# Causal ALiBi attention, then layer norm and a routed LoRA feed-forward layer

A Trainium2 kernel in raw Bass, and a series of changes to it. Each change is traced through the code, then its result is given.

The kernel projects queries, keys and values from normalised inputs, splits queries and keys into bf16 parts, and runs attention on 16 pairs of one early and one late unit of four heads. In step k the tensor engine computes row-maximum slots for pair k in PSUM banks 0 to 2, scores for pair k-1 in banks 3 to 6 and probability-value products in bank 7. VectorE reduces the slots, GpSimd splits each unit's negated maxima into three bf16 parts, and the sync queue's `max_rows` places them in rows 106 to 108 of `q_op`, so that the score matmul subtracts the maximum. ScalarE takes exponentials and copies outputs, which travel through DRAM to be normalised before the output projection and the feed-forward part. Counting semaphores order the engines; inside hardware loops most waits add a stride per iteration through `at_loop`.

## The inputs

The reference program's inputs, by name, type and shape:

~~~text
L0_attn_hidden_states: float32 [2, 1024, 512]
L0_attn_Wqkv: float32 [512, 544]
L0_attn_Wo: float32 [512, 512]
L0_ffn_W_base: float32 [512, 512]
L0_ffn_b_base: float32 [512]
L0_ffn_W_gate: float32 [8, 512]
L0_ffn_A: float32 [8, 16, 512]
L0_ffn_B: float32 [8, 512, 16]
~~~

## The kernel

This version passes the check below. Parts that the changes do not touch are left out, as marked.

~~~python
from contextlib import ExitStack
import concourse.bass as bass
from concourse import mybir
F32 = mybir.dt.float32
BF16 = mybir.dt.bfloat16
U32 = mybir.dt.uint32
ALU = mybir.AluOpType
ACT = mybir.ActivationFunctionType
AX_X = mybir.AxisListType.X
P = 128
B, S, D = 2, 1024, 512
H, DH = 32, 16
E, R = 8, 16
KC = D // P
CH = 512
QT = CH // P
NCH = B * S // CH
UH = 4
PAIRS = H // UH // 2
NB = 2 * PAIRS
NK = B * NB
NU = 2 * NK
PARTS = ((0, 0), (0, 1), (0, 2), (1, 0), (1, 1), (2, 0))
ROW_ALIBI = len(PARTS) * DH
N_ALIBI = 10
ROW_MAX = ROW_ALIBI + N_ALIBI
ROWS = ROW_MAX + 3
N_STAIR = P // DH - 1
STAIR_ROWS = ROWS + N_STAIR
QSCALE = DH ** -0.5
EPS = 1e-5
VW = 32
TURN_AFTER = 3
LAG = 2
XW = E * R + E
NT = B * S // P
LINKS_PER_TILE = 16
class Chain:
    def __init__(self, eng, sem):
        self.eng, self.sem, self.n, self.i, self.per = eng, sem, 0, None, 0
    def link(self, ins, plain_next=False):
        ins.then_inc(self.sem, 1)
        self.n += 1
        self.eng.wait_ge(self.sem, self.n if self.i is None else self.n + self.i * self.per)
        if plain_next:
            self.eng.nop(nofuse=True)
    def enter(self, i, per):
        self.i, self.per, self.first = i, per, self.n
    def leave(self, times):
        assert self.n - self.first == self.per
        self.n, self.i = self.first + times * self.per, None
def max_slots(late):
    out = []
    for t in range(QT):
        if late:
            out += [("full", late, t, (j,)) for j in range(UH)]
        per = 2 if t < 2 else 1
        out += [("diag", late, t, tuple(range(j, j + per))) for j in range(0, UH, per)]
    return out
EARLY_SLOTS = len(max_slots(0))
SLOTS = max_slots(0) + max_slots(1)
TURN = [EARLY_SLOTS + TURN_AFTER, len(SLOTS) + 1]
SLOTS.insert(TURN[0], ("turn", 0, None, None))
SLOTS.insert(TURN[1], ("turn", 1, None, None))
NSL = len(SLOTS)
NSB = 3
TILES = [(0, t, P * t) for t in range(QT)] + [(1, t, max(0, P * (t - QT))) for t in range(2 * QT)]
NTI = len(TILES)
DIAGS = 2 * QT
HALVES = [2 if CH - off > 256 else 1 for _, _, off in TILES]
SC0 = [sum(HALVES[:n]) for n in range(NTI + 1)]
NSC = SC0[NTI]
def pe_order(k):
    work = []
    for n, (late, t, off) in enumerate(TILES):
        w = CH - off
        if 1 <= k <= NK:
            work.append((UH // HALVES[n] * w, ("scores", k - 1, (n, 0))))
        m, v = (k - 1, n - LAG) if n >= LAG else (k - 2, n - LAG + NTI)
        if 0 <= m < NK:
            work.append((UH * (CH - TILES[v][2]), ("values", m, v)))
        if 1 <= k <= NK and HALVES[n] == 2:
            work.append((UH // 2 * w, ("scores", k - 1, (n, 1))))
        if k == NK + 1 and n == LAG - 1:
            break
    slots = [("slot", k, r) for r in range(NSL)] if k < NK else []
    total = sum(w for w, _ in work)
    cost = [slot_time(slot) for slot in SLOTS] if slots else []
    out, done, put = [], 0, 0
    for w, piece in work:
        while put < len(slots) - 1 and sum(cost[:put + 1]) <= SLOTS_AHEAD * CH + sum(cost) * done / total:
            out.append(slots[put])
            put += 1
        done += w
        out.append(piece)
    return out + slots[put:]
def slot_time(slot):
    kind, _, t, js = slot
    return P if kind == "turn" else CH if kind == "full" else len(js) * (P * (t + 1) + CH // 8)
OUT_AMONG = [(0, 0), (1, 0), (2, 0), (3, 0), (9, 0), (9, 1), (10, 0), (11, 0)]
TURN_AT = 8
def early_slots():
    out, r = {}, 0
    for (c, m), n in EARLY_COUNTS.items():
        out[c, m] = range(r, r + n)
        r += n
    assert r == NSL
    return out
EARLY_COUNTS = {(2, 0): 4, (2, 1): 4, (2, 2): 4, (2, 3): 6, (2, 4): 6, (3, 0): 5, (3, 1): 4, (3, 2): 4, (3, 3): 4, (3, 4): 1}
RING = [(c, m) if m != "v" else (c - 1, 5) for c in range(NCH) for m in ([0, "v", 1, 2, 3, 4] if c else range(5))] + [(NCH - 1, 5)]
SLOTS_AHEAD = 2.0
assert NSC % 2 == 0 and NSL % NSB == 0 and NTI % 4 == 0
def build(nc, x, wqkv, wo, wb, ag, lora, bias, ident_in, future_in, kmask_in, kalibi_in, qalibi_in, stair_in, iota_in, out):
    with ExitStack() as ctx:
        def sb(name, shape, dt=F32):
            return ctx.enter_context(nc.sbuf_tensor(name, shape, dt))
        def sem(name):
            return ctx.enter_context(nc.semaphore(name))
        q_dram = nc.dram_tensor("q_dram", (NCH, 3, D, CH), BF16, kind="Internal").ap()
        o_dram = nc.dram_tensor("o_dram", (NU, P, CH), F32, kind="Internal").ap()
        sum_dram = nc.dram_tensor("sum_dram", (NU, UH, CH), F32, kind="Internal").ap()
        rcp_dram = nc.dram_tensor("rcp_dram", (NU, UH, CH), F32, kind="Internal").ap()
        AR = PAIRS * CH
        arena = sb("arena", [P, 2 * AR * 2 + H * CH])
        q_op = arena[:, 4 * AR:4 * AR + H * CH].bitcast(BF16)
        q_op_pairs = q_op[:, :].rearrange("p (l g n) -> p l g n", g=PAIRS, l=2)
        def heads_of(c):
            return arena[:, c * 2 * AR:c * 2 * AR + AR].rearrange("p (g q) -> p g q", g=PAIRS)
        def rcps_of(c):
            return arena[:, c * 2 * AR + AR:(c + 1) * 2 * AR].rearrange("p (g q) -> p g q", g=PAIRS)
        work = sb("work", [P, 4 * UH * CH])
        probs = work[:, :].rearrange("p (r j q) -> p r j q", r=4, j=UH)
        xnT = work[:, 0:2 * KC * CH].rearrange("p (r k q) -> p r k q", r=2, k=KC)
        q4 = work[:, 4096:4096 + 2 * CH].rearrange("p (r q) -> p r q", r=2)
        qpart = work[:, 5120:5120 + 6 * CH].bitcast(BF16).rearrange("p (r a q) -> p r a q", r=4, a=3)
        k_tmp = sb("k_tmp", [P, 3 * CH + 3 * CH // 2])
        def x2_of(c):
            at = k_tmp[:, 0:QT * D] if c == 0 else work[:, (c - 1) * QT * D:c * QT * D]
            return at.rearrange("p (n d) -> p n d", d=D)
        x_sb = sb("x_sb", [P, 2, QT, D])
        k_op = sb("k_op", [P, B, S], BF16)
# ... lines 142 to 161 left out
        newt = sb("newt", [P, QT])
        negm = sb("negm", [P, 2, 2, UH * QT])
        m_t = sb("m_t", [UH * QT, 2, P])
        m_rest = sb("m_rest", [UH * QT, P])
        m_part = sb("m_part", [UH * QT, 2, 3, P], BF16)
        o_sb = sb("o_sb", [P, 2, CH])
        sums = sb("sums", [P, 2 * P])
# ... lines 169 to 177 left out
        psum = ctx.enter_context(nc.psum_tensor("psum", [P, 8, 512], F32))
# ... lines 179 to 188 left out
        xn_ready = sem("xn_ready")
        turned = sem("turned")
        xnT_ready = sem("xnT_ready")
        proj_full = sem("proj_full")
        proj_free = sem("proj_free")
        q_hi_ready = sem("q_hi_ready")
        q_split = sem("q_split")
        q_stored = sem("q_stored")
        vt_full = sem("vt_full")
        v_ready = sem("v_ready")
        k_ready = sem("k_ready")
        dve_chain = sem("dve_chain")
        q_loaded = sem("q_loaded")
        slot_full = sem("slot_full")
        slot_free = sem("slot_free")
        max_late = sem("max_late")
        pool_chain = sem("pool_chain")
        m_split = sem("m_split")
        m_loaded = sem("m_loaded")
        s_full = sem("s_full")
        exp_done = sem("exp_done")
        diag_done = sem("diag_done")
        pv_done = sem("pv_done")
        o_copied = sem("o_copied")
        o_stored = sem("o_stored")
        sums_in = sem("sums_in")
        rcp_ready = sem("rcp_ready")
        rcp_stored = sem("rcp_stored")
        heads_in = [sem(f"heads_in{c}") for c in range(NCH)]
        x2_in = [sem(f"x2_in{c}") for c in range(NCH)]
        att_ready = sem("att_ready")
        y_full = sem("y_full")
        x1_ready = sem("x1_ready")
        var2_ready = sem("var2_ready")
        ln2_done = sem("ln2_done")
        guess2 = sem("guess2")
        xn2_ready = sem("xn2_ready")
# ... lines 226 to 241 left out
        def at_loop(base, i, per):
            return base if i is None else base + i * per
        def unit_col(u, j, i):
            g, s = (u % (2 * NB)) // 4, (u // 2) % 2
            return at_loop((((PAIRS * (u % 2) + g) * 2 + s) * UH + j) * CH, i, 2 * UH * CH)
        @block.sync
        def _(sp):
# ... lines 249 to 254 left out
            for b in range(B):
                sp.dma_start(k_op[ROW_ALIBI:STAIR_ROWS, b, :], kalibi_in).then_inc(c_in, 16)
            sp.dma_start(q_op[ROW_ALIBI:ROW_MAX, :], qalibi_in).then_inc(c_in, 16)
            for a in range(2):
                sp.dma_start(q_op[ROWS:STAIR_ROWS, a * H * CH:(a + 1) * H * CH], stair_in).then_inc(c_in, 16)
            sp.dma_start(iota[:], iota_in).then_inc(c_in, 16)
            for c in (2, 3):
                sp.wait_ge(turned, QT * (c - 1))
                sp.dma_start(x_sb[:, c % 2], x_rows[c]).then_inc(x_in[c % 2], 16)
            def load_queries(c):
                sp.wait_ge(q_loaded, 16 * 6 * c)
                sp.wait_ge(q_stored, 16 * 4 * (c + 1))
                for n, (a, _) in enumerate(PARTS):
                    sp.dma_start(q_op_pairs[DH * n:DH * (n + 1), c % 2].rearrange("d g (h q) -> d (g h) q", q=CH),
                                 q_dram[c, a].rearrange("(h d) q -> d h q", d=DH)).then_inc(q_loaded, 16)
            def load_pair(g, i=None):
                sp.wait_ge(q_loaded, at_loop(16 * 12 * (1 + g), i, 16 * 12))
                plain_next()
                sp.wait_ge(s_full, at_loop(NSC * 2 * (g + 1), i, 2 * NSC))
                plain_next()
                gi = at_loop(g, i, 1)
                for late in range(2):
                    for n, (a, _) in enumerate(PARTS):
                        sp.dma_start(q_op_pairs[DH * n:DH * (n + 1), late, bass.ds(gi, 1)].rearrange("d g (h q) -> d (g h) q", q=CH),
                                     q_dram[NCH // 2 + late, a, bass.ds(gi * P, P)].rearrange("(h d) q -> d h q", d=DH)
                                     ).then_inc(q_loaded, 16)
            def plain_next():
                sp.nop(nofuse=True)
            def store_unit(u, i=None):
                uu = at_loop(u, i, 4)
                sp.wait_ge(o_copied, at_loop(u + 1, i, 4))
                plain_next()
                if u:
                    sp.wait_ge(o_stored, at_loop(32 * u, i, 128))
                    plain_next()
                sp.dma_start(o_dram[bass.ds(uu, 1)].rearrange("u p q -> (u p) q"), o_sb[:, u % 2]).then_inc(o_stored, 16)
                ones = DH * (1 - (u // 2) % 2)
                sp.dma_start(sum_dram[bass.ds(uu, 1)].rearrange("u j q -> (u j) q"),
                             o_sb[ones:P:VW, u % 2]).then_inc(o_stored, 16)
            def max_rows(u, i=None):
                sp.wait_ge(m_split, at_loop(u + 1, i, 4))
                plain_next()
                if u:
                    sp.wait_ge(m_loaded, at_loop(48 * u, i, 192))
                    plain_next()
                for a in range(3):
                    sp.dma_start(q_op[ROW_MAX + a:ROW_MAX + a + 1, bass.ds(unit_col(u, 0, i), UH * CH)].rearrange("o (n q) -> o n q", q=P),
                                 m_part[:, u % 2, a]).then_inc(m_loaded, 16)
            def load_sums(b):
                sp.wait_ge(o_stored, 32 * 2 * NB * (b + 1))
                if b:
                    sp.wait_ge(rcp_stored, 16 * b)
                sp.dma_start(sums[:], sum_dram[2 * NB * b:2 * NB * (b + 1)].rearrange("u j (s q) -> (u j s) q", s=2)
                             ).then_inc(sums_in, 16)
            def store_rcps(b):
                sp.wait_ge(rcp_ready, b + 1)
                sp.dma_start(rcp_dram[2 * NB * b:2 * NB * (b + 1)].rearrange("u j (s q) -> (u j s) q", s=2), sums[:]
                             ).then_inc(rcp_stored, 16)
            def load_heads(c):
                b = c // 2
                sp.wait_ge(rcp_stored, 16 * (b + 1))
                units = slice(2 * NB * b, 2 * NB * (b + 1))
                o_c = o_dram[units].rearrange("(g s l) p q -> l s p g q", s=2, l=2)[c % 2]
                r_c = rcp_dram[units].rearrange("(g s l) j q -> l s j g q", s=2, l=2)[c % 2]
                for j in range(UH):
                    for s in range(2):
                        p0 = VW * j + DH * s
                        sp.dma_start(heads_of(c)[p0:p0 + DH], o_c[s, p0:p0 + DH]).then_inc(heads_in[c], 16)
                        sp.dma_start(rcps_of(c)[p0:p0 + DH],
                                     r_c[s, j:j + 1].broadcast_to((DH, PAIRS, CH))).then_inc(heads_in[c], 16)
            def step(k, i=None):
                if k >= 2:
                    store_unit(2 * k - 3, i)
                if k < NK:
                    max_rows(2 * k, i)
                if 1 <= k <= NK:
                    store_unit(2 * k - 2, i)
                if k < NK:
                    max_rows(2 * k + 1, i)
            load_queries(0)
            load_queries(1)
            sp.dma_start(wo_sb[:], wo.rearrange("(k p) n -> p k n", p=P)).then_inc(w2_in, 16)
            sp.dma_start(wb_sb[:], wb.rearrange("(k p) n -> p k n", p=P)).then_inc(w2_in, 16)
            sp.dma_start(ag_sb[:], ag.rearrange("(k p) n -> p k n", p=P)).then_inc(w2_in, 16)
            sp.dma_start(lora_sb[:], lora).then_inc(w2_in, 16)
            sp.dma_start(bias_sb[:], bias).then_inc(w2_in, 16)
            step(0)
            sp.wait_ge(k_ready, NCH)
            sp.wait_ge(v_ready, NCH)
            sp.dma_start(x2_of(0), x_rows[0]).then_inc(x2_in[0], 16)
            step(1)
            with sp.Fori(0, PAIRS - 1) as i:
                step(2, i)
                load_pair(0, i)
                step(3, i)
            step(NB)
            load_pair(PAIRS - 1)
            step(NB + 1)
            load_sums(0)
            step(NB + 2)
            store_rcps(0)
            load_heads(0)
            step(NB + 3)
            load_heads(1)
            with sp.Fori(0, PAIRS - 2) as i:
                step(NB + 4, i)
                step(NB + 5, i)
            step(NK)
            step(NK + 1)
            sp.wait_ge(pv_done, NTI * NK)
            load_sums(1)
            sp.dma_start(x2_of(1), x_rows[1]).then_inc(x2_in[1], 16)
# ... lines 367 to 370 left out
            with sp.Fori(0, NT // 2) as i:
                for s in range(2):
                    sp.wait_ge(y_ready, i * 2 + s + 1)
                    plain_next()
                    sp.dma_start(out_rows[bass.ds(i * 2 + s, 1)].rearrange("n p d -> (n p) d"), y_sb[:, s]).then_inc(out_sem[s], 16)
            for s in range(2):
                sp.wait_ge(out_sem[s], 16 * (NT // 2))
        @block.tensor
        def _(pe):
# ... lines 380 to 389 left out
            def ring_bank(c, m):
                n = RING.index((c, m))
                if n >= 3:
                    old_c, old_m = RING[n - 3]
                    if old_m < 5:
                        pe.wait_ge(proj_free, 5 * old_c + old_m + 1)
                    else:
                        pe.wait_ge(v_ready, old_c + 1)
                return psum[:, 5 + n % 3]
            def project(c, m, slots):
                if m == 0:
                    pe.wait_ge(xnT_ready, QT * (c + 1))
                width = P if m < 4 else 112
                bank = ring_bank(c, m)
                for k in range(KC):
                    last = nc.tensor.matmul(bank[0:width], wqkv_sb[:, k, P * m:P * m + width], xnT[:, c % 2, k, :],
                                            start=(k == 0), stop=(k == KC - 1))
                    if k == KC - 1:
                        last.then_inc(proj_full, 1)
                    for r in slots[len(slots) * k // KC:len(slots) * (k + 1) // KC]:
                        max_slot(0, r, None)
            def values(c):
                bank = ring_bank(c, 5)
                pe.wait_ge(proj_free, 5 * c + 5)
                for t in range(QT):
                    last = nc.tensor.transpose(bank[:, 112 * t:112 * (t + 1)], kv[:, t * P:(t + 1) * P], ident[0:112, 0:112])
                last.then_inc(vt_full, 1)
            def max_slot(k, r, i):
                kind, late, t, js = SLOTS[r]
                idx, per = NSL * k + r, 2 * NSL
                if idx >= NSB:
                    pe.wait_ge(slot_free, at_loop(idx - NSB + 1, i, per))
                bank = psum[:, idx % NSB]
                if kind == "turn":
                    if late:
                        pe.wait_ge(max_late, at_loop(k + 1, i, 2))
                    else:
                        pe.wait_ge(slot_free, at_loop(NSL * k + EARLY_SLOTS, i, per))
                    nc.tensor.transpose(bank[0:UH * QT, 0:P], negm[:, late, 0, :], ident[:]).then_inc(slot_full, 1)
                    return
                if k == 0 and r == EARLY_SLOTS:
                    pe.wait_ge(k_ready, 2)
                    pe.wait_ge(q_loaded, 16 * 6 * 2)
                b = k // NB
                width = P * (t + 1) if kind == "diag" else CH
                k0 = CH * late if kind == "diag" else 0
                for a, j in enumerate(js):
                    col = unit_col(2 * k + late, j, i) + t * P
                    last = nc.tensor.matmul(bank[:, a * width:(a + 1) * width], q_op[0:ROW_MAX, bass.ds(col, P)],
                                            k_op[0:ROW_MAX, b, k0:k0 + width],
                                            start=True, stop=True)
                last.then_inc(slot_full, 1)
            def scores(m, at, i):
                n, hp = at
                late, t, off = TILES[n]
                b, w = m // NB, CH - off
                if t == 0 and hp == 0:
                    pe.wait_ge(m_loaded, at_loop(48 * (2 * m + late + 1), i, 192))
                heads = UH // HALVES[n]
                idx = NSC * m + SC0[n] + hp
                if idx >= 2:
                    pe.wait_ge(exp_done, at_loop(idx - 1, i, 2 * NSC))
                for a in range(heads):
                    col = unit_col(2 * m + late, heads * hp + a, i) + off
                    at = psum[:, NSB + 2 * (idx % 2) + (a if heads == 2 else a * w // CH)]
                    at = at[:, 0:w] if heads == 2 else at[:, a * w % CH:a * w % CH + w]
                    diag = P if t >= QT * late else 0
                    if diag:
                        last = nc.tensor.matmul(at[:, 0:P], k_op[0:STAIR_ROWS, b, t * P:(t + 1) * P],
                                                q_op[0:STAIR_ROWS, bass.ds(col, P)], start=True, stop=True)
                    if diag < w:
                        last = nc.tensor.matmul(at[:, diag:w], k_op[0:ROWS, b, t * P:(t + 1) * P],
                                                q_op[0:ROWS, bass.ds(col + diag, w - diag)], start=True, stop=True)
                last.then_inc(s_full, 1)
            def values_product(m, n, i):
                late, t, off = TILES[n]
                b, u = m // NB, 2 * m + late
                if t == 0 and not u:
                    pe.wait_ge(v_ready, NCH)
                if t == 0 and u:
                    pe.wait_ge(o_copied, at_loop(u, i, 4))
                pe.wait_ge(exp_done, at_loop(NSC * m + SC0[n + 1], i, 2 * NSC))
                if t >= QT * late:
                    pe.wait_ge(diag_done, at_loop(DIAGS * m + QT * late + t - QT * late + 1, i, 2 * DIAGS))
                last_tile = QT * (1 + late) - 1
                for j in range(UH):
                    last = nc.tensor.matmul(psum[VW * j:VW * (j + 1), 7, off:CH], v_op[:, b * (S // P) + t, m % 2, :],
                                            probs[:, n % 4, j, 0:CH - off], start=(t == 0), stop=(t == last_tile))
                last.then_inc(pv_done, 1)
            def step(k, i=None):
                for what, m, n in pe_order(k):
                    if k == 1 and what == "scores" and n == (0, 1):
                        values(NCH - 1)
                    if k == NK and what == "scores" and n in OUT_AMONG:
                        tile, g = divmod(OUT_AMONG.index(n), PAIRS)
                        out_proj(tile, None, (g,))
                    if k == NK and what == "scores" and n == (TURN_AT, 0):
                        turn_xn2(0, None)
                    {"slot": max_slot, "scores": scores, "values": values_product}[what](m, n, i)
            def out_proj(n, i, some=range(PAIRS)):
                if n == 0 and 0 in some:
                    pe.wait_ge(slot_free, NSL * NK)
                pe.wait_ge(att_ready, at_loop(n + 1, i, 2))
                if n >= 2:
                    pe.wait_ge(x1_ready, at_loop(n - 1, i, 2))
                for g in some:
                    last = nc.tensor.matmul(psum[:, n % 2], att[:, n % 2, g, :], wo_sb[:, g, :], start=(g == 0), stop=(g == PAIRS - 1))
                if g == PAIRS - 1:
                    last.then_inc(y_full, 1)
            def turn_xn2(n, i):
                pe.wait_ge(xn2_ready, at_loop(n + 1, i, 2))
                if n >= 2:
                    pe.wait_ge(xn2T_ready, at_loop(n - 1, i, 2))
                for k in range(KC):
                    last = nc.tensor.transpose(psum[:, 2 + n % 2, k * P:(k + 1) * P], xn2[:, n % 2, k * P:(k + 1) * P], ident[:])
                last.then_inc(turned2, 1)
# ... lines 506 to 516 left out
            def turn_hw(n, i):
                pe.wait_ge(hw_ready, at_loop(n + 1, i, 2))
                if n >= 1:
                    pe.wait_ge(hwT_ready, at_loop(n, i, 2))
                nc.tensor.transpose(psum[:, 5, 0:P], hw[:, n % 2], ident[:]).then_inc(hw_turned, 1)
            def lora_out(n, i):
                pe.wait_ge(hwT_ready, at_loop(n + 1, i, 2))
                nc.tensor.matmul(psum[:, 6 + n % 2], hwT[:, n % 2], lora_sb[:], start=False, stop=True).then_inc(z_full, 1)
# ... lines 525 to 539 left out
            for c in range(NCH):
# ... lines 541 to 544 left out
                for m in range(5):
                    project(c, m, among.get((c, m), ()))
                    if m == 0 and c:
                        values(c - 1)
                    if m in (1, 2) and c + 1 < NCH:
# ... lines 550 to 573 left out
        def _(act):
            def rstd_first(c):
                act.wait_ge(var_ready, c + 1)
                nc.scalar.activation(lnv[:], ve[:], ACT.Ln).then_inc(ln_done, 1)
                act.wait_ge(ln_done, c + 1)
                nc.scalar.activation(rstd[:], lnv[:], ACT.Exp, scale=-0.5).then_inc(rstd_guess, 1)
            def xnT_copies(c, tiles=range(QT)):
                for t in tiles:
                    n = QT * c + t
                    act.wait_ge(turned, n + 1)
                    if t == 0 and c >= 2:
                        act.wait_ge(proj_full, 5 * (c - 1))
                    nc.scalar.copy(xnT[:, c % 2, :, t * P:(t + 1) * P],
                                   psum[:, NSB + n % 2].rearrange("p (k q) -> p k q", k=KC)).then_inc(xnT_ready, 1)
# ... lines 588 to 597 left out
            def keys_values(c):
                act.wait_ge(proj_full, 5 * c + 5)
                if c:
                    act.wait_ge(k_ready, c)
                    act.wait_ge(vt_full, c)
                nc.scalar.copy(kv[:], psum[0:112, 5 + RING.index((c, 4)) % 3]).then_inc(proj_free, 1)
# ... lines 604 to 637 left out
            def copy_unit(u, i=None):
                act.wait_ge(pv_done, at_loop(NTI * (u // 2) + (NTI if u % 2 else QT), i, 2 * NTI))
                if u >= 2:
                    act.wait_ge(o_stored, at_loop(32 * (u - 1), i, 128))
                nc.scalar.copy(o_sb[:, u % 2], psum[:, 7]).then_inc(o_copied, 1)
            def step(k, i=None):
                m = k - 1
                for n in range(NTI):
                    exps(m, n, i)
                    if k == NK and n == 5:
                        guess(0, None)
                    if k == NK and n == TURN_AT:
                        copy_xn2T(0, None)
                    if k == NK and n == NTI - 1:
                        guess(1, None)
            def guess(n, i):
                act.wait_ge(var2_ready, at_loop(n + 1, i, 2))
                nc.scalar.activation(ff[:, n % 2, 2:3], ff[:, n % 2, 1:2], ACT.Ln).then_inc(ln2_done, 1)
                act.wait_ge(ln2_done, at_loop(n + 1, i, 2))
                nc.scalar.activation(ff[:, n % 2, 3:4], ff[:, n % 2, 2:3], ACT.Exp, scale=-0.5).then_inc(guess2, 1)
            def copy_xn2T(n, i):
                act.wait_ge(turned2, at_loop(n + 1, i, 2))
                if n >= 2:
                    act.wait_ge(z_full, at_loop(n - 1, i, 2))
                nc.scalar.copy(xn2T[:, n % 2], psum[:, 2 + n % 2].rearrange("p (k q) -> p k q", k=KC)).then_inc(xn2T_ready, 1)
            def second_weight(n, i):
                act.wait_ge(gap_ready, at_loop(n + 1, i, 2))
                nc.scalar.activation(ff[:, n % 2, 6:7], ff[:, n % 2, 5:6], ACT.Exp).then_inc(e2_ready, 1)
            def copy_hwT(n, i):
                act.wait_ge(hw_turned, at_loop(n + 1, i, 2))
                if n >= 2:
                    act.wait_ge(z_full, at_loop(n - 1, i, 2))
                nc.scalar.copy(hwT[:, n % 2], psum[:, 5, 0:P]).then_inc(hwT_ready, 1)
            def ffn_step(n, i=None):
                if 2 <= n <= NT:
                    copy_xn2T(n - 1, i)
                if 2 <= n:
                    copy_hwT(n - 2, i)
                if 2 <= n < NT:
                    guess(n, i)
                if 1 <= n <= NT:
                    second_weight(n - 1, i)
# ... lines 680 to 698 left out
        def _(dve):
# ... lines 700 to 702 left out
            def newton(r, v, t):
                link(nc.vector.tensor_tensor(t, r, r, ALU.mult))
                link(nc.vector.tensor_tensor(t, t, v, ALU.mult))
                link(nc.vector.tensor_scalar(t, t, -0.5, 1.5, ALU.mult, ALU.add))
                link(nc.vector.tensor_tensor(r, r, t, ALU.mult))
# ... lines 708 to 719 left out
            def normalised(c, tiles):
                if tiles[0] == 0:
                    dve.wait_ge(rstd_guess, c + 1)
                    dve.wait_ge(var_ready, c + 1)
                    newton(rstd[:], ve[:], newt[:])
                for t in tiles:
                    nc.vector.tensor_scalar(x_sb[:, c % 2, t], x_sb[:, c % 2, t], mv[:, t, 0:1], rstd[:, t:t + 1],
                                            ALU.subtract, ALU.mult).then_inc(xn_ready, 1)
            def split_queries(c, m):
                n = 4 * c + m
                dve.wait_ge(q_hi_ready, n + 1)
                link(nc.vector.tensor_tensor(q4[:, n % 2], q4[:, n % 2], qpart[:, n % 4, 0], ALU.subtract))
                link(nc.vector.tensor_copy(qpart[:, n % 4, 1], q4[:, n % 2]))
                nc.vector.tensor_tensor(qpart[:, n % 4, 2], q4[:, n % 2], qpart[:, n % 4, 1], ALU.subtract).then_inc(q_split, 1)
# ... lines 734 to 750 left out
            KEY_PIECES = 7
            def copy_values(c):
                dve.wait_ge(vt_full, c + 1)
                v = psum[:, 5 + RING.index((c, 5)) % 3, 0:QT * 112].rearrange("p (t n) -> p t n", t=QT)[:, :, 96:112]
                nc.vector.tensor_copy(v_op[:, QT * c:QT * (c + 1), 0, 0:DH], v)
                nc.vector.tensor_copy(v_op[:, QT * c:QT * (c + 1), 1, DH:VW], v).then_inc(v_ready, 1)
            def step(k, i=None, some=range(NSL)):
                for r in some:
                    kind, late, t, js = SLOTS[r]
                    idx = NSL * k + r
                    if kind == "turn":
                        u = 2 * k + late
                        if late:
                            dve.wait_ge(slot_free, at_loop(idx, i, 2 * NSL))
                            nc.vector.tensor_tensor(negm[:, 1, 0, :], negm[:, 1, 0, :], negm[:, 1, 1, :], ALU.min
                                                    ).then_inc(max_late, 1)
                        dve.wait_ge(slot_full, at_loop(idx + 1, i, 2 * NSL))
                        if u >= 2:
                            dve.wait_ge(m_split, at_loop(u - 1, i, 4))
                        nc.vector.tensor_copy(m_t[:, u % 2], psum[0:UH * QT, idx % NSB, 0:P]).then_inc(slot_free, 1)
                        continue
                    dve.wait_ge(slot_full, at_loop(idx + 1, i, 2 * NSL))
                    width = P * (t + 1) if kind == "diag" else CH
                    where = 1 if kind == "full" else 0
                    if kind == "diag":
                        if i is not None:
                            dve.nop(nofuse=True)
                        for a, j in enumerate(js):
                            keys = psum[:, idx % NSB, a * width:(a + 1) * width]
                            last = nc.vector.tensor_tensor_reduce(keys, keys, future[:, CH - width:CH], -1.0, 3e38, ALU.add, ALU.min,
                                                                  negm[:, late, 0, j * QT + t:j * QT + t + 1])
                        last.then_inc(slot_free, 1)
                        continue
                    dst = negm[:, late, where, :].rearrange("p (j t) -> p j t", t=QT)[:, js[0]:js[-1] + 1, t]
                    nc.vector.tensor_reduce(dst, psum[:, idx % NSB, 0:len(js) * width].rearrange("p (a k) -> p a k", a=len(js)),
                                            AX_X, ALU.max, negate=True).then_inc(slot_free, 1)
            def reciprocals(b):
                dve.wait_ge(sums_in, 16 * (b + 1))
                nc.vector.reciprocal(sums[:], sums[:]).then_inc(rcp_ready, 1)
# ... lines 790 to 815 left out
            for piece in range(KEY_PIECES):
                step(1, None, range(2 * piece, 2 * piece + 2))
                split_keys(NCH - 1, piece)
            step(1, None, range(2 * KEY_PIECES, NSL))
            for b in range(B):
                if b:
# ... lines 822 to 829 left out
            def residual(n, i):
                dve.wait_ge(y_full, at_loop(n + 1, i, 2))
                if n >= 2:
                    dve.wait_ge(x1b_ready, at_loop(n - 1, i, 2))
                nc.vector.tensor_tensor(x1[:, n % 2], x2_of(n // QT)[:, bass.ds(at_loop(n % QT, i, 2), 1)].rearrange("p n d -> p (n d)"), psum[:, n % 2], ALU.add).then_inc(x1_ready, 1)
                dve.wait_ge(x1_ready, at_loop(n + 1, i, 2))
                link(nc.vector.bn_stats(stats[:, n % 2], x1[:, n % 2]), plain_next=True)
                link(nc.vector.bn_aggr(mv[:, n % 2], stats[:, n % 2]))
                nc.vector.tensor_scalar(ff[:, n % 2, 1:2], mv[:, n % 2, 1:2], EPS, None, ALU.add).then_inc(var2_ready, 1)
            def norm2(n, i):
                dve.wait_ge(guess2, at_loop(n + 1, i, 2))
                newton(ff[:, n % 2, 3:4], ff[:, n % 2, 1:2], ff[:, n % 2, 4:5])
                if n >= 2:
                    dve.wait_ge(turned2, at_loop(n - 1, i, 2))
                nc.vector.tensor_scalar(xn2[:, n % 2], x1[:, n % 2], mv[:, n % 2, 0:1], ff[:, n % 2, 3:4],
                                        ALU.subtract, ALU.mult).then_inc(xn2_ready, 1)
            def route_first(n, i):
                f = ff[:, n % 2]
                dve.wait_ge(h_full, at_loop(n + 1, i, 2))
                link(nc.vector.tensor_copy(f[:, 8:16], psum[:, 4, E * R:XW]), plain_next=True)
                link(nc.vector.max(f[:, 16:24], f[:, 8:16]), plain_next=True)
                link(nc.vector.max_index(idx8[:, n % 2], f[:, 16:24], f[:, 8:16]))
                link(nc.vector.tensor_copy(f[:, 24:32], idx8[:, n % 2]))
                nc.vector.tensor_tensor(f[:, 5:6], f[:, 17:18], f[:, 16:17], ALU.subtract).then_inc(gap_ready, 1)
# ... lines 854 to 867 left out
            def finish(n, i):
                dve.wait_ge(z_full, at_loop(n + 1, i, 2))
                dve.wait_ge(x1b_ready, at_loop(n + 1, i, 2))
                if n >= 2:
                    dve.wait_ge(out_sem[n % 2], at_loop(16 * (n // 2), i, 16))
                nc.vector.tensor_tensor(y_sb[:, n % 2], x1b[:, n % 2], psum[:, 6 + n % 2], ALU.add).then_inc(y_ready, 1)
# ... lines 874 to 895 left out
                        ffn_step(QT * c + s, i)
                    chain.leave(QT // 2)
            ffn_step(NT)
            ffn_step(NT + 1)
        @block.gpsimd
        def _(pool):
            def store_queries(c, m):
                n = 4 * c + m
                pool.wait_ge(q_split, n + 1)
                if n:
                    pool.wait_ge(q_stored, 16 * n)
                pool.dma_start(q_dram[c, :, P * m:P * (m + 1)].rearrange("a r q -> r a q"),
                               qpart[:, n % 4]).then_inc(q_stored, 16)
            def plain_next():
                pool.nop(nofuse=True)
            def split_max(u, i):
                pool.wait_ge(slot_free, at_loop(NSL * (u // 2) + TURN[u % 2] + 1, i, 2 * NSL))
                if u >= 2:
                    pool.wait_ge(m_loaded, at_loop(48 * (u - 1), i, 192))
                plain_next()
                k = 4 * u
                mt, mp = m_t[:, u % 2], m_part[:, u % 2]
                nc.gpsimd.tensor_copy(mp[:, 0], mt).then_inc(pool_chain, 1)
                pool.wait_ge(pool_chain, at_loop(k + 1, i, 16))
                nc.gpsimd.tensor_tensor(out=m_rest[:], in0=mt, in1=mp[:, 0], op=ALU.subtract).then_inc(pool_chain, 1)
                pool.wait_ge(pool_chain, at_loop(k + 2, i, 16))
                plain_next()
                nc.gpsimd.tensor_copy(mp[:, 1], m_rest[:]).then_inc(pool_chain, 1)
                pool.wait_ge(pool_chain, at_loop(k + 3, i, 16))
                nc.gpsimd.tensor_tensor(out=m_rest[:], in0=m_rest[:], in1=mp[:, 1], op=ALU.subtract).then_inc(pool_chain, 1)
                pool.wait_ge(pool_chain, at_loop(k + 4, i, 16))
                plain_next()
                nc.gpsimd.tensor_copy(mp[:, 2], m_rest[:]).then_inc(m_split, 1)
            def zero_future(m, late, i):
                for n, (l, t, off) in enumerate(TILES):
                    if l != late or t < QT * late:
                        continue
                    pool.wait_ge(exp_done, at_loop(NSC * m + SC0[n + 1], i, 2 * NSC))
                    plain_next()
                    d = probs[:, n % 4, :, 0:P]
                    nc.gpsimd.affine_select(out=d, in_=d, compare_op=ALU.is_ge, fill=0.0, base=0,
                                            pattern=[[0, UH], [1, P]], channel_multiplier=-1).then_inc(diag_done, 1)
            def step(k, i=None):
                for late in range(2):
                    if k:
                        zero_future(k - 1, late, i)
                    if k < NK:
                        split_max(2 * k + late, i)
                    if k == NK - 1 and not late:
                        pool.wait_ge(heads_in[0], 16 * 4 * UH)
                        normalise(0, None)
                        normalise(1, None)
            def normalise(n, i):
                c = n // QT
                if n >= 2:
                    pool.wait_ge(y_full, at_loop(n - 1, i, 2))
                tok = bass.ds(at_loop((n % QT) * P, i, 2 * P), P)
                nc.gpsimd.tensor_tensor(out=att[:, n % 2], in0=heads_of(c)[:, :, tok], in1=rcps_of(c)[:, :, tok],
                                        op=ALU.mult).then_inc(att_ready, 1)
            def add_bias(n, i):
                pool.wait_ge(x1_ready, at_loop(n + 1, i, 2))
                if n >= 2:
                    pool.wait_ge(y_ready, at_loop(n - 1, i, 2))
                nc.gpsimd.tensor_tensor(out=x1b[:, n % 2], in0=x1[:, n % 2], in1=bias_sb[:], op=ALU.add).then_inc(x1b_ready, 1)
            def ffn_step(n, i=None):
                if 2 <= n < NT:
                    normalise(n, i)
                if n:
                    add_bias(n - 1, i)
# ... lines 965 to 971 left out
            for b in range(B):
                if b:
                    step(NB * b)
                step(NB * b + 1)
                with pool.Fori(0, PAIRS - 1 - b) as i:
                    step(NB * b + 2, i)
                    step(NB * b + 3, i)
            step(NK - 2)
            step(NK - 1)
            step(NK)
            pool.wait_ge(w2_in, 16 * N_W2)
            for n in range(QT):
                ffn_step(n)
            for c in range(1, NCH):
                pool.wait_ge(heads_in[c], 16 * 4 * UH)
                with pool.Fori(0, QT // 2) as i:
                    for s in range(2):
                        ffn_step(QT * c + s, i)
            ffn_step(NT)
def constants():
    import numpy as np
    bf16 = np.dtype("bfloat16")
    def parts(a, n):
        out, rest = [], np.asarray(a, np.float64)
        for _ in range(n):
            out.append(rest.astype(np.float32).astype(bf16))
            rest = rest - out[-1].astype(np.float64)
        return out
    slopes = ((2.0 ** (-(2.0 ** (3 - np.log2(H))))) ** np.arange(1, H + 1)).astype(np.float32).astype(np.float64)
    pos = np.arange(S, dtype=np.float64)
    slope_rows = [np.broadcast_to(a[:, None], (H, S)) for a in parts(slopes, 3)]
    q_rows = np.stack(slope_rows + slope_rows + parts(-slopes[:, None] * pos[None, :], 4))
    q_rows = q_rows.reshape(N_ALIBI, PAIRS, UH, 2, 2, CH).transpose(0, 4, 1, 3, 2, 5).reshape(N_ALIBI, 2 * H * CH)
    one = np.ones(S)
    stairs = [DH * r for r in range(1, N_STAIR + 1)]
# ... lines 1007 to 1010 left out
    return {
        "ident": np.eye(P, dtype=np.float32),
        "future": np.triu(np.full((P, CH), -1e30, np.float32), CH - P + 1) + 0.0,
        "kmask": kmask,
        "kalibi": k_rows,
        "qalibi": q_rows,
        "stair": np.tile([np.where(pos[:P] < r, -1e30, 0.0) for r in stairs], (1, H * QT)).astype(bf16),
        "iota": np.broadcast_to(np.arange(E, dtype=np.float32), (P, E)).copy(),
    }
def kernel(L0_attn_hidden_states, L0_attn_Wqkv, L0_attn_Wo, L0_ffn_W_base, L0_ffn_b_base, L0_ffn_W_gate, L0_ffn_A, L0_ffn_B):
# ... lines 1021 to 1037 left out
    for name, a in arrays.items():
        a = np.ascontiguousarray(a)
        fed[f"in_{name}"] = a
        args.append(nc.dram_tensor(f"in_{name}", a.shape, mybir.dt.from_np(a.dtype), kind="ExternalInput").ap())
    out = nc.dram_tensor("out", (B * S, D), F32, kind="ExternalOutput").ap()
# ... lines 1043 to 1046 left out
~~~

## The check

Each version is built for the chip and then run in the instruction-level simulator with its race detector on. The run must end, and the outputs must be finite and agree with the reference within bounds. A version can fail by a data race (a PSUM bank conflict among them), a semaphore race, a deadlock, NaN or inf, wrong values, a read of memory that it has not written, or a refusal by the build. The simulator fills memory that was never written with NaN and refuses most reads of bytes that still belong to an earlier tile.

## Change 1, to the kernel above

~~~diff
--- before.py
+++ after.py
@@ -444,7 +444,7 @@
                 late, t, off = TILES[n]
                 b, w = m // NB, CH - off
                 if t == 0 and hp == 0:
-                    pe.wait_ge(m_loaded, at_loop(48 * (2 * m + late + 1), i, 192))
+                    pe.wait_ge(m_loaded, at_loop(16 * (2 * m + late + 1), i, 64))
                 heads = UH // HALVES[n]
                 idx = NSC * m + SC0[n] + hp
                 if idx >= 2:
~~~

The wait on `m_loaded` in the tensor engine's `scores` goes from 48 per unit and 192 per loop iteration to 16 and 64, while `max_rows` and `split_max` stay as printed. Two things are to be checked: whether the new count is reached only after all three rows of the unit have landed in `q_op`, and whether the stride of 64 matches what `max_rows` adds to `m_loaded` per iteration.

`max_rows(u)` issues three transfers, one for each `a in range(3)`, and each ends in `.then_inc(m_loaded, 16)`, so a unit adds 48. No wait stands between the three; the queue's own `m_loaded` wait of `48 * u`, which unit 0 skips, comes ahead of all of them. For unit 0 `scores` now waits for 16 * (0 + 0 + 1) = 16. The Trainium skill's DMA page says that every participating engine posts its own increment and that transfers in flight on one semaphore fill each other's counts. Sixteen may thus be one whole row or pieces of all three. The matmul behind the wait reads `q_op[0:STAIR_ROWS, bass.ds(col, P)]`, which includes rows 106 to 108, and nothing else orders it after the remaining transfers. The wait on `m_loaded` is a race.

Per loop iteration `max_rows` serves four units and adds 192, while the wait rises by 64. Unit 1 already asks for only 32, which unit 0's 48 covers before any row of unit 1 is loaded. This second fault lies later in the tensor engine's order, so unit 0's wait is met first.

Verdict: it fails with a semaphore race.

Result: the version failed with a semaphore race.

~~~text
SemaphoreRace: PE (I-1218) waits for semaphore $132 m_loaded >= 16, which can be met by SP (I-95) (incremented it to 16) and also by SP (I-97) (incremented it to 48): on hardware the wait may pass after either.
~~~

## Change 2, to the kernel above

~~~diff
--- before.py
+++ after.py
@@ -85,18 +85,14 @@
             break
     slots = [("slot", k, r) for r in range(NSL)] if k < NK else []
     total = sum(w for w, _ in work)
-    cost = [slot_time(slot) for slot in SLOTS] if slots else []
     out, done, put = [], 0, 0
     for w, piece in work:
-        while put < len(slots) - 1 and sum(cost[:put + 1]) <= SLOTS_AHEAD * CH + sum(cost) * done / total:
-            out.append(slots[put])
-            put += 1
         done += w
+        upto = min(NSL - 1, round(NSL * done / (SLOTS_BY * total)))
+        out += slots[put:upto]
+        put = max(put, upto)
         out.append(piece)
     return out + slots[put:]
-def slot_time(slot):
-    kind, _, t, js = slot
-    return P if kind == "turn" else CH if kind == "full" else len(js) * (P * (t + 1) + CH // 8)
 OUT_AMONG = [(0, 0), (1, 0), (2, 0), (3, 0), (9, 0), (9, 1), (10, 0), (11, 0)]
 TURN_AT = 8
 def early_slots():
@@ -108,7 +104,7 @@
     return out
 EARLY_COUNTS = {(2, 0): 4, (2, 1): 4, (2, 2): 4, (2, 3): 6, (2, 4): 6, (3, 0): 5, (3, 1): 4, (3, 2): 4, (3, 3): 4, (3, 4): 1}
 RING = [(c, m) if m != "v" else (c - 1, 5) for c in range(NCH) for m in ([0, "v", 1, 2, 3, 4] if c else range(5))] + [(NCH - 1, 5)]
-SLOTS_AHEAD = 2.0
+SLOTS_BY = 0.92
 assert NSC % 2 == 0 and NSL % NSB == 0 and NTI % 4 == 0
 def build(nc, x, wqkv, wo, wb, ag, lora, bias, ident_in, future_in, kmask_in, kalibi_in, qalibi_in, stair_in, iota_in, out):
     with ExitStack() as ctx:
@@ -117,6 +113,7 @@
         def sem(name):
             return ctx.enter_context(nc.semaphore(name))
         q_dram = nc.dram_tensor("q_dram", (NCH, 3, D, CH), BF16, kind="Internal").ap()
+        m_dram = nc.dram_tensor("m_dram", (NU, 3, UH * QT, P), BF16, kind="Internal").ap()
         o_dram = nc.dram_tensor("o_dram", (NU, P, CH), F32, kind="Internal").ap()
         sum_dram = nc.dram_tensor("sum_dram", (NU, UH, CH), F32, kind="Internal").ap()
         rcp_dram = nc.dram_tensor("rcp_dram", (NU, UH, CH), F32, kind="Internal").ap()
@@ -204,6 +201,7 @@
         max_late = sem("max_late")
         pool_chain = sem("pool_chain")
         m_split = sem("m_split")
+        m_stored = sem("m_stored")
         m_loaded = sem("m_loaded")
         s_full = sem("s_full")
         exp_done = sem("exp_done")
@@ -444,7 +442,7 @@
                 late, t, off = TILES[n]
                 b, w = m // NB, CH - off
                 if t == 0 and hp == 0:
-                    pe.wait_ge(m_loaded, at_loop(48 * (2 * m + late + 1), i, 192))
+                    pe.wait_ge(m_loaded, at_loop(16 * (2 * m + late + 1), i, 64))
                 heads = UH // HALVES[n]
                 idx = NSC * m + SC0[n] + hp
                 if idx >= 2:
@@ -911,7 +909,7 @@
             def split_max(u, i):
                 pool.wait_ge(slot_free, at_loop(NSL * (u // 2) + TURN[u % 2] + 1, i, 2 * NSL))
                 if u >= 2:
-                    pool.wait_ge(m_loaded, at_loop(48 * (u - 1), i, 192))
+                    pool.wait_ge(m_stored, at_loop(16 * (u - 1), i, 64))
                 plain_next()
                 k = 4 * u
                 mt, mp = m_t[:, u % 2], m_part[:, u % 2]
~~~

The change places slots in `pe_order` by count, declares `m_dram` and `m_stored`, makes `scores` wait for 16 per unit on `m_loaded`, and makes `split_max` wait on `m_stored`. Two things are to be checked: whether the `m_loaded` count in `scores` implies that all three rows of the unit are in `q_op`, and whether `m_stored` reaches every count that `split_max` waits for.

`max_rows` is untouched: per unit it starts three transfers into rows 106, 107 and 108 of `q_op`, each adding 16 to `m_loaded`, with no wait between them. `scores` for unit 0 now asks for 16. By the Trainium skill's DMA page an engine's increment says only that its own share has landed, and transfers in flight together mix in a shared count. Sixteen is therefore met by one finished row or by a mixture, while the next matmul reads all of `q_op[0:STAIR_ROWS, bass.ds(col, P)]`. The wait on `m_loaded` fixes no single event, which is a semaphore race.

`m_stored` is a name that this diff creates, and its only other line with that name is the wait in `split_max`. The count stays 0, while unit 2 asks for 16 * (2 - 1) = 16, so that queue would stop for good. `split_max(2)` stands in step 1 behind `zero_future(0, 0, i)`, whose `exp_done` waits count exponentials of the scores behind unit 0's wait. The race is therefore met first.

Verdict: it fails with a semaphore race.

Result: the version failed with a semaphore race.

~~~text
SemaphoreRace: PE (I-1215) waits for semaphore $133 m_loaded >= 16, which can be met by SP (I-95) (incremented it to 16) and also by SP (I-97) (incremented it to 48): on hardware the wait may pass after either.
~~~

## Change 3, to the kernel above

~~~diff
--- before.py
+++ after.py
@@ -85,18 +85,14 @@
             break
     slots = [("slot", k, r) for r in range(NSL)] if k < NK else []
     total = sum(w for w, _ in work)
-    cost = [slot_time(slot) for slot in SLOTS] if slots else []
     out, done, put = [], 0, 0
     for w, piece in work:
-        while put < len(slots) - 1 and sum(cost[:put + 1]) <= SLOTS_AHEAD * CH + sum(cost) * done / total:
-            out.append(slots[put])
-            put += 1
         done += w
+        upto = min(NSL - 1, round(NSL * done / (SLOTS_BY * total)))
+        out += slots[put:upto]
+        put = max(put, upto)
         out.append(piece)
     return out + slots[put:]
-def slot_time(slot):
-    kind, _, t, js = slot
-    return P if kind == "turn" else CH if kind == "full" else len(js) * (P * (t + 1) + CH // 8)
 OUT_AMONG = [(0, 0), (1, 0), (2, 0), (3, 0), (9, 0), (9, 1), (10, 0), (11, 0)]
 TURN_AT = 8
 def early_slots():
@@ -108,7 +104,7 @@
     return out
 EARLY_COUNTS = {(2, 0): 4, (2, 1): 4, (2, 2): 4, (2, 3): 6, (2, 4): 6, (3, 0): 5, (3, 1): 4, (3, 2): 4, (3, 3): 4, (3, 4): 1}
 RING = [(c, m) if m != "v" else (c - 1, 5) for c in range(NCH) for m in ([0, "v", 1, 2, 3, 4] if c else range(5))] + [(NCH - 1, 5)]
-SLOTS_AHEAD = 2.0
+SLOTS_BY = 0.92
 assert NSC % 2 == 0 and NSL % NSB == 0 and NTI % 4 == 0
 def build(nc, x, wqkv, wo, wb, ag, lora, bias, ident_in, future_in, kmask_in, kalibi_in, qalibi_in, stair_in, iota_in, out):
     with ExitStack() as ctx:
@@ -117,6 +113,7 @@
         def sem(name):
             return ctx.enter_context(nc.semaphore(name))
         q_dram = nc.dram_tensor("q_dram", (NCH, 3, D, CH), BF16, kind="Internal").ap()
+        m_dram = nc.dram_tensor("m_dram", (NU, 3, UH * QT, P), BF16, kind="Internal").ap()
         o_dram = nc.dram_tensor("o_dram", (NU, P, CH), F32, kind="Internal").ap()
         sum_dram = nc.dram_tensor("sum_dram", (NU, UH, CH), F32, kind="Internal").ap()
         rcp_dram = nc.dram_tensor("rcp_dram", (NU, UH, CH), F32, kind="Internal").ap()
@@ -204,6 +201,7 @@
         max_late = sem("max_late")
         pool_chain = sem("pool_chain")
         m_split = sem("m_split")
+        m_stored = sem("m_stored")
         m_loaded = sem("m_loaded")
         s_full = sem("s_full")
         exp_done = sem("exp_done")
@@ -292,14 +290,17 @@
                 sp.dma_start(sum_dram[bass.ds(uu, 1)].rearrange("u j q -> (u j) q"),
                              o_sb[ones:P:VW, u % 2]).then_inc(o_stored, 16)
             def max_rows(u, i=None):
+                uu = at_loop(u, i, 4)
                 sp.wait_ge(m_split, at_loop(u + 1, i, 4))
                 plain_next()
+                sp.dma_start(m_dram[bass.ds(uu, 1)].rearrange("u a n q -> n (u a) q"), m_part[:, u % 2]).then_inc(m_stored, 16)
+                sp.wait_ge(m_stored, at_loop(16 * (u + 1), i, 64))
+                plain_next()
                 if u:
-                    sp.wait_ge(m_loaded, at_loop(48 * u, i, 192))
+                    sp.wait_ge(m_loaded, at_loop(16 * u, i, 64))
                     plain_next()
-                for a in range(3):
-                    sp.dma_start(q_op[ROW_MAX + a:ROW_MAX + a + 1, bass.ds(unit_col(u, 0, i), UH * CH)].rearrange("o (n q) -> o n q", q=P),
-                                 m_part[:, u % 2, a]).then_inc(m_loaded, 16)
+                sp.dma_start(q_op[ROW_MAX:ROWS, bass.ds(unit_col(u, 0, i), UH * CH)],
+                             m_dram[bass.ds(uu, 1)].rearrange("u a n q -> (u a) (n q)")).then_inc(m_loaded, 16)
             def load_sums(b):
                 sp.wait_ge(o_stored, 32 * 2 * NB * (b + 1))
                 if b:
@@ -444,7 +445,7 @@
                 late, t, off = TILES[n]
                 b, w = m // NB, CH - off
                 if t == 0 and hp == 0:
-                    pe.wait_ge(m_loaded, at_loop(48 * (2 * m + late + 1), i, 192))
+                    pe.wait_ge(m_loaded, at_loop(16 * (2 * m + late + 1), i, 64))
                 heads = UH // HALVES[n]
                 idx = NSC * m + SC0[n] + hp
                 if idx >= 2:
@@ -911,7 +912,7 @@
             def split_max(u, i):
                 pool.wait_ge(slot_free, at_loop(NSL * (u // 2) + TURN[u % 2] + 1, i, 2 * NSL))
                 if u >= 2:
-                    pool.wait_ge(m_loaded, at_loop(48 * (u - 1), i, 192))
+                    pool.wait_ge(m_stored, at_loop(16 * (u - 1), i, 64))
                 plain_next()
                 k = 4 * u
                 mt, mp = m_t[:, u % 2], m_part[:, u % 2]
~~~

The change places slots in `pe_order` by count, and `max_rows` now stores `m_part` to `m_dram` and loads the three `q_op` rows back in one transfer, with waits recounted. Two things are to be checked: whether `m_dram` is complete, and laid out as `q_op` takes it, when the load reads it, and whether the `m_stored` and `m_loaded` counts in `split_max` and `scores` match what `max_rows` adds.

`max_rows` stores `m_part[:, u % 2]`, 16 by 3 by 128, through the view `u a n q -> n (u a) q`, then waits for `m_stored` at 16 * (u + 1) before it issues the load. One store is in flight at a time, so that count means unit u has landed; the Trainium skill's DMA page names this wait as what orders a transfer after one that wrote its source. In `m_dram` each part is a run of 16 * 128 columns indexed by n = 4j + t. `q_op` uses `unit_col(u, 0, i)` plus 512j + 128t, the same order. Each of the 32 units has its own block.

A unit adds 16 to each semaphore, and an iteration of four units adds 64, the strides in use. `split_max(u)` waits for 16 * (u - 1), so the store of unit u - 2 has finished reading that half of `m_part`; the load reads only `m_dram`. `scores` waits for 16 * (u + 1), and `sp.wait_ge(m_loaded, at_loop(16 * u, i, 64))` keeps one load in flight, so all three rows are present. `pe_order` still emits each slot once and in order through `slots[put:upto]` and the closing `slots[put:]`. The early turn, r = 15, which GpSimd takes before it zeroes the late diagonals, comes out before scores (4, 1), or (5, 0) at k = 1, and so ahead of the values of tile 8 at n = 10.

Verdict: it passes the check.

Result: the version passed the check.

## Change 4, to the kernel above

~~~diff
--- before.py
+++ after.py
@@ -85,18 +85,14 @@
             break
     slots = [("slot", k, r) for r in range(NSL)] if k < NK else []
     total = sum(w for w, _ in work)
-    cost = [slot_time(slot) for slot in SLOTS] if slots else []
     out, done, put = [], 0, 0
     for w, piece in work:
-        while put < len(slots) - 1 and sum(cost[:put + 1]) <= SLOTS_AHEAD * CH + sum(cost) * done / total:
-            out.append(slots[put])
-            put += 1
         done += w
+        upto = min(NSL - 1, round(NSL * done / (SLOTS_BY * total)))
+        out += slots[put:upto]
+        put = max(put, upto)
         out.append(piece)
     return out + slots[put:]
-def slot_time(slot):
-    kind, _, t, js = slot
-    return P if kind == "turn" else CH if kind == "full" else len(js) * (P * (t + 1) + CH // 8)
 OUT_AMONG = [(0, 0), (1, 0), (2, 0), (3, 0), (9, 0), (9, 1), (10, 0), (11, 0)]
 TURN_AT = 8
 def early_slots():
@@ -108,7 +104,7 @@
     return out
 EARLY_COUNTS = {(2, 0): 4, (2, 1): 4, (2, 2): 4, (2, 3): 6, (2, 4): 6, (3, 0): 5, (3, 1): 4, (3, 2): 4, (3, 3): 4, (3, 4): 1}
 RING = [(c, m) if m != "v" else (c - 1, 5) for c in range(NCH) for m in ([0, "v", 1, 2, 3, 4] if c else range(5))] + [(NCH - 1, 5)]
-SLOTS_AHEAD = 2.0
+SLOTS_BY = 0.92
 assert NSC % 2 == 0 and NSL % NSB == 0 and NTI % 4 == 0
 def build(nc, x, wqkv, wo, wb, ag, lora, bias, ident_in, future_in, kmask_in, kalibi_in, qalibi_in, stair_in, iota_in, out):
     with ExitStack() as ctx:
~~~

In `pe_order` the slots are now placed among the scores and values pieces by their number, scaled by `SLOTS_BY`, in place of the cost from `slot_time` and `SLOTS_AHEAD`. Two things are to be checked: whether every slot of a step is still emitted exactly once and in the order of `SLOTS`, and whether the new interleaving leaves every `slot_free`, `exp_done` and `m_loaded` wait satisfiable.

`slots` holds r = 0 to 41. Each piece appends `slots[put:upto]`, then `put = max(put, upto)`; `done` only grows, `upto` is capped at 41, and the return adds `slots[put:]`. Every slot therefore comes once, in order, with the late turn after all pieces. At k = 0 `work` is empty, so `total` is never a divisor.

`slot_free` asks for the slot three back, which VectorE takes in the same order. Scores of step k need `m_loaded` for pair k-1, whose slots all stood in step k-1. Scores and values keep their mutual order, so their `exp_done` waits still look back.

The remaining link is GpSimd: `split_max(2 * k + late, i)` for the early unit precedes `zero_future` of the late tiles, so late `diag_done` needs turn r = 15. For k from 2 to 15 `total` is 36864, and ahead of scores (4, 1) `done` is 13312: round(42 * 13312 / 33914.88) = 16, so r = 15 is out. At k = 1 it is out before scores (5, 0). Values of tile 8, the first to need it, come at n = 10. Every wait is satisfiable.

Verdict: it passes the check.

Result: the version passed the check.

## Change 5, on top of change 3

~~~diff
--- before.py
+++ after.py
@@ -445,7 +445,7 @@
                 late, t, off = TILES[n]
                 b, w = m // NB, CH - off
                 if t == 0 and hp == 0:
-                    pe.wait_ge(m_loaded, at_loop(16 * (2 * m + late + 1), i, 64))
+                    pe.wait_ge(m_loaded, at_loop(48 * (2 * m + late + 1), i, 192))
                 heads = UH // HALVES[n]
                 idx = NSC * m + SC0[n] + hp
                 if idx >= 2:
~~~

The wait on `m_loaded` in the tensor engine's `scores` goes from 16 per unit and 64 per loop iteration to 48 and 192, while `max_rows` keeps its single load per unit. Two things are to be checked: whether `m_loaded` can reach the count that `scores` waits for at each unit outside the loops, and whether the stride of 192 matches what `max_rows` adds per iteration.

`max_rows` in the version it starts from adds 16 to `m_loaded` per unit. On the sync queue `step(0)` serves units 0 and 1, which makes 32, and `sp.wait_ge(k_ready, NCH)` stands before `step(1)`, where unit 2 would bring 48. `scores` for unit 0 now asks for 48 * (0 + 0 + 1) = 48, so the tensor engine stops at the first scores piece of step 1.

Ahead of that piece `pe_order(1)` emits round(42 * 1024 / (0.92 * 35328)) = 1 slot. VectorE runs `step(1, None, range(2 * piece, 2 * piece + 2))` before each `split_keys(NCH - 1, piece)`, so it waits for the second slot, `slot_full` 44, before any key piece of the last chunk. That slot is behind the blocked scores, so `k_ready` cannot reach 4 and unit 2 is never loaded. Past that wait, `max_rows(2)` would still need `split_max(2)`, which asks `slot_free` for 42 + 15 + 1 = 58. The circle is closed.

The stride fails too: four units add 64 per iteration against 192. All 32 units give 512, and unit 0's wait stops the kernel before any loop.

Verdict: it deadlocks.

Result: the version deadlocked.

~~~text
DeadlockException: Deadlock detected!
simulate(): machine quiescent with 36 timeline(s) still parked — deadlock:
  core 0 I-10339: parked on DeviceAcquire { device: Engine { engine: DVE, component: WAIT_STAGE }, role: OTHER, parts: DeviceParts { mask: 65535, mode: 0 } }
  core 0 I-10340: parked on DeviceAcquire { device: Engine { engine: DVE, component: WAIT_STAGE }, role: OTHER, parts: DeviceParts { mask: 65535, mode: 0 } }
  core 0 I-10341: parked on DeviceAcquire { device: Engine { engine: DVE, component: WAIT_STAGE }, role: OTHER, parts: DeviceParts { mask: 65535, mode: 0 } }
  core 0 I-10342: parked on DeviceAcquire { device: Engine { engine: DVE, component: WAIT_STAGE }, role: OTHER, parts: DeviceParts { mask: 65535, mode: 0 } }
[cut]
~~~
